# Clearing of the aggregate replicas moved into the edge phase, with a two-replica head for the scatter-adds, and reordered steps in the finish phase

A Trainium2 kernel in raw Bass, reviewed for correctness before it was run.

## The reference

~~~python
import numpy as np
import jax
import jax.numpy as jnp
def _softmax(x, axis=-1):
    return jax.nn.softmax(x, axis=axis)
def _gelu(x):
    return jax.nn.gelu(x, approximate=True)
def _silu(x):
    return jax.nn.silu(x)
def _sigmoid(x):
    return jax.nn.sigmoid(x)
def _layernorm(x, axis=-1, eps=1e-05):
    m = jnp.mean(x, axis=axis, keepdims=True)
    v = jnp.var(x, axis=axis, keepdims=True)
    return (x - m) / jnp.sqrt(v + eps)
def _scatter_add(tgt, idx, src, axis=0):
    return tgt.at[idx].add(src)
def _segment_sum(src, seg, n):
    return jax.ops.segment_sum(src, seg, n)
kernel_name = 'mk_gnn_resnorm_d1_gnn_r8_51b17e'
def setup_inputs(seed: int=0):
    np.random.seed(seed)
    _w = jnp.asarray
    def _rec_inputs():
        import jax
        import jax.numpy as jnp
        _gk = jax.random.key(seed)
        x = -8.776e-05 + 1 * jax.random.normal(jax.random.fold_in(_gk, 1), (12500, 128), jnp.float32)
        src = jax.random.randint(jax.random.fold_in(_gk, 2), (400000,), 0, 12500, jnp.int32)
        dst = jnp.minimum((12500 * jax.random.uniform(jax.random.fold_in(_gk, 3), (400000,)) ** 2.0).astype(jnp.int32), 99999)
        _o = jnp.argsort(dst, stable=True)
        src = src[_o]
        dst = dst[_o]
        edge_attr_20 = jax.random.uniform(jax.random.fold_in(_gk, 12), (400000, 20), jnp.float32, 0.0, 1)
        edge_weight = jax.random.uniform(jax.random.fold_in(_gk, 13), (400000,), jnp.float32, 0.0, 0.999998)
        return (x, src, dst, edge_attr_20, edge_weight)
    x, src, dst, edge_attr_20, edge_weight = _rec_inputs()
    def _L0_gnn_setup():
        import jax, jax.numpy as jnp
        import numpy as np
        import math
        LOG2 = math.log(2.0)
        def shifted_softplus(x):
            return jax.nn.softplus(x) - LOG2
        key = jax.random.key(seed)
        ks = jax.random.split(key, 12)
        n_atoms, n_pairs = (5000, 80000)
        d_basis, d_filt, n_rbf = (128, 128, 20)
        x = jax.random.normal(ks[0], (n_atoms, d_basis), dtype=jnp.float32)
        f_ij = jax.random.uniform(ks[1], (n_pairs, n_rbf), dtype=jnp.float32)
        idx_i = jax.random.randint(ks[2], (n_pairs,), 0, n_atoms)
        idx_j = jax.random.randint(ks[3], (n_pairs,), 0, n_atoms)
        rcut_ij = jax.random.uniform(ks[4], (n_pairs,), dtype=jnp.float32)
        s_in = 1.0 / math.sqrt(d_basis)
        s_f = 1.0 / math.sqrt(n_rbf)
        s_out = 1.0 / math.sqrt(d_filt)
        W_in = jax.random.uniform(ks[5], (d_filt, d_basis), minval=-s_in, maxval=s_in)
        b_in = jax.random.uniform(ks[6], (d_filt,), minval=-s_in, maxval=s_in)
        W_f = jax.random.uniform(ks[7], (d_filt, n_rbf), minval=-s_f, maxval=s_f)
        b_f = jax.random.uniform(ks[8], (d_filt,), minval=-s_f, maxval=s_f)
        W_out = jax.random.uniform(ks[9], (d_basis, d_filt), minval=-s_out, maxval=s_out)
        b_out = jax.random.uniform(ks[10], (d_basis,), minval=-s_out, maxval=s_out)
        return {'x': x, 'f_ij': f_ij, 'idx_i': idx_i, 'idx_j': idx_j, 'rcut_ij': rcut_ij, 'W_in': W_in, 'b_in': b_in, 'W_f': W_f, 'b_f': b_f, 'W_out': W_out, 'b_out': b_out}
    _L0_gnn_all = _L0_gnn_setup()
    _L0_gnn_in = {k: v for k, v in _L0_gnn_all.items() if k in ('W_in', 'b_in', 'W_f', 'b_f', 'W_out', 'b_out')}
    del _L0_gnn_all
    return {'x': x, 'src': src, 'dst': dst, 'edge_attr_20': edge_attr_20, 'edge_weight': edge_weight, 'L0_gnn_W_in': _L0_gnn_in['W_in'], 'L0_gnn_b_in': _L0_gnn_in['b_in'], 'L0_gnn_W_f': _L0_gnn_in['W_f'], 'L0_gnn_b_f': _L0_gnn_in['b_f'], 'L0_gnn_W_out': _L0_gnn_in['W_out'], 'L0_gnn_b_out': _L0_gnn_in['b_out']}
def reference(x, src, dst, edge_attr_20, edge_weight, L0_gnn_W_in, L0_gnn_b_in, L0_gnn_W_f, L0_gnn_b_f, L0_gnn_W_out, L0_gnn_b_out):
    import jax
    import jax.numpy as jnp
    def _L0_gnn_ref(x, f_ij, idx_i, idx_j, rcut_ij, W_in, b_in, W_f, b_f, W_out, b_out):
        import jax, jax.numpy as jnp
        import numpy as np
        import math
        LOG2 = math.log(2.0)
        def shifted_softplus(x):
            return jax.nn.softplus(x) - LOG2
        n_atoms = x.shape[0]
        h = x @ W_in.T + b_in
        Wij = shifted_softplus(f_ij @ W_f.T + b_f) * rcut_ij[:, None]
        x_ij = h[idx_j] * Wij
        agg = jax.ops.segment_sum(x_ij, idx_i, num_segments=n_atoms)
        return shifted_softplus(agg @ W_out.T + b_out)
    x = _layernorm(x + _L0_gnn_ref(x, edge_attr_20, src, dst, edge_weight, L0_gnn_W_in, L0_gnn_b_in, L0_gnn_W_f, L0_gnn_b_f, L0_gnn_W_out, L0_gnn_b_out), axis=-1)
    return x
_drawn_inputs = setup_inputs
def setup_inputs(seed=0):
    import zlib
    import numpy as np
    out = dict(_drawn_inputs(seed))
    spreads = {}
    factors = {}
    for name, (base, spread) in spreads.items():
        noise = np.random.default_rng([zlib.crc32(name.encode()), seed]).standard_normal(out[name].shape)
        drawn = base * np.exp(spread * noise) if base else spread * noise
        out[name] = jnp.asarray(drawn.astype(out[name].dtype))
    for name, factor in factors.items():
        out[name] = (out[name] * factor).astype(out[name].dtype)
    return out
~~~

## The kernel before

This version passed the check below.

Parts that the change does not touch are left out, as marked.

~~~python
from contextlib import ExitStack
import concourse.bass as bass
from concourse import mybir
ALU = mybir.AluOpType
ACT = mybir.ActivationFunctionType
AX_X = mybir.AxisListType.X
F32 = mybir.dt.float32
BF16 = mybir.dt.bfloat16
I32 = mybir.dt.int32
P = 128
QUAD = 4
QE = QUAD * P
GROUP = 2
GT = GROUP * QUAD
GE = GROUP * QE
REPLICAS = QUAD
EPS = 1e-5
C_SRC, C_WEIGHT, C_DUMMY, C_NODE = 0, GT, 2 * GT, 3 * GT
COLS = 3 * GT + 1
CREDIT = 4
HS = 5
def after(k):
    return k + CREDIT + 1
def quad_of(i, j):
    return i * (2 * GROUP) + j
def group_of(i, j):
    return i * 2 + j // GROUP
def prepare(nc, t):
    A_, S = t["dram"], t["sbuf"]
    cols_all, ident, tri = S["cols_all"], S["ident"], S["tri"]
    nodes_pad, tiles, groups = t["nodes_pad"], t["tiles"], t["groups"]
    blocks = -(-groups // P)
    hi_mask = (-(-t["nodes"] // P) * P - 1)
    hi_mask = (1 << hi_mask.bit_length()) - P
    nq = nodes_pad // QE
    passes = nq // HS
    NA = A_["w_fT"].shape[0]
    assert nq % HS == 0 and hi_mask < (1 << 15)
    with ExitStack() as ctx:
        def sb(name, shape, dt):
            return ctx.enter_context(nc.sbuf_tensor(f"{name}_sb", shape, dt))
        def sem(name):
            return ctx.enter_context(nc.semaphore(f"{name}_sem"))
# ... lines 44 to 53 left out
        least = sb("least", [P, blocks], F32)
        most = sb("most", [P, blocks], F32)
        span = sb("span", [P, blocks], F32)
        wide = sb("wide", [P, blocks], F32)
        wide_any = sb("wide_any", [P, 1], F32)
        base_int = sb("base_int", [P, blocks], I32)
        base_bc = sb("base_bc", [P, groups], I32)
        part_i = sb("part_i", [P, 1], I32)
        part = sb("part", [P, 1], F32)
        dummy = sb("dummy_row", [P, 1], F32)
        ones_col = sb("ones_col", [P, 1], F32)
        ones_sq = sb("ones_sq", [P, P], F32)
        zeros, zeroed = S["zeros"], t["zeroed"]
        xT = sb("xT", [P, HS, QE], F32)
        h_sb = sb("h_sb", [P, HS, QE], F32)
        w_in = sb("w_in", [P, P], F32)
        b_in = sb("b_in", [P, P], F32)
        h_ps = ctx.enter_context(nc.psum_tensor("h_ps", [P, HS, QE], F32))
        flag_ps = ctx.enter_context(nc.psum_tensor("flag_ps", [P, QE], F32))
        dstg_in, nat_in = sem("dstg_in"), sem("nat_in")
        col_in, w_in_sem, wts_in, tab_in = sem("col_in"), sem("w_in_sem"), sem("wts_in"), sem("tab_in")
        xT_in = [sem(f"xT_in{s}") for s in range(HS)]
        h_out = [sem(f"h_out{s}") for s in range(HS)]
        rows_out, base_out, base_in, basebc_in = (sem("rows_out"), sem("base_out"), sem("base_in"),
                                                  sem("basebc_in"))
        zeros_set, part_set, dummy_set = sem("zeros_set"), sem("part_set"), sem("dummy_set")
        lims_set, lims_done, span_done = (sem("lims_set"), sem("lims_done"),
                                                      sem("span_done"))
        base_done, flag_mm, flag_done, hi_masked = sem("base_done"), sem("flag_mm"), sem("flag_done"), sem("hi_masked")
        hi_done, lo_done, cols_set, h_mm, h_done = (sem("hi_done"), sem("lo_done"), sem("cols_set"), sem("h_mm"),
                                                    sem("h_done"))
        iota_done, sel_zero, sel_set = (sem("iota_done"), sem("sel_zero"),
                                                   sem("sel_set"))
        wf_zero, wf_in = sem("wf_zero"), sem("wf_in")
        masks_base, masks_done, weights_set = sem("masks_base"), sem("masks_done"), sem("weights_set")
        zeros_again = zeros[:].rearrange("p (a f) -> p a f", a=1).broadcast_to([P, 8, nodes_pad // 8])
        def agg_flat(r):
            return A_["agg"][r].rearrange("(p a) f -> p (a f)", p=P).rearrange("p (b c) -> p b c", b=8)
        block = ctx.enter_context(nc.Block())
        @block.sync
        def _(sp):
            for b in range(blocks):
                n = min(P, groups - b * P)
                sp.dma_start(dst_g[0:n, b, :], A_["dst_g"][b * P:b * P + n]).then_inc(dstg_in, 16)
            sp.dma_start(src_nat[:], A_["src_nat"]).then_inc(nat_in, 16)
            sp.dma_start(w_in[:], A_["w_inT"]).then_inc(wts_in, 16)
            sp.dma_start(b_in[:], A_["b_in"]).then_inc(wts_in, 16)
            def load_x(i, s, again):
                if again:
                    sp.wait_ge(h_mm, i * HS + (s + 1 - HS))
                sp.dma_start(xT[:, s, :], A_["xT"][:, bass.ds(i * (HS * QE) + s * QE, QE)]).then_inc(xT_in[s], 16)
            for s in range(HS):
                load_x(0, s, False)
            sp.dma_start(src_col[:], A_["src_col"]).then_inc(col_in, 16)
            sp.dma_start(w_col[:], A_["w_col"]).then_inc(w_in_sem, 16)
            sp.wait_ge(base_done, 1)
            for b in range(blocks):
                n = min(P, groups - b * P)
                sp.dma_start(A_["bases"][b * P:b * P + n], base_int[0:n, b:b + 1]).then_inc(base_out, 16)
            with sp.Fori(1, passes) as i:
                for s in range(HS):
                    load_x(i, s, True)
            sp.wait_ge(base_out, 16 * blocks)
            bases_row = A_["bases"].rearrange("g a -> a g")
            sp.dma_start(S["base_row"][:], bases_row[:, 0:groups]).then_inc(base_in, 16)
            sp.dma_start(base_bc[:], bases_row[:, 0:groups].broadcast_to([P, groups])).then_inc(basebc_in, 16)
            sp.wait_ge(wf_zero, 1)
            for q in range(QUAD):
                sl = slice(q * P, (q + 1) * P)
                sp.dma_start(S["w_f"][q * NA:(q + 1) * NA, sl], A_["w_fT"]).then_inc(wf_in, 16)
                sp.dma_start(S["w_f"][QUAD * NA:QUAD * NA + 1, sl], A_["b_f"]).then_inc(wf_in, 16)
            sp.dma_start(S["w_out"][:], A_["w_outT"]).then_inc(tab_in, 16)
            sp.dma_start(S["b_out"][:], A_["b_out"]).then_inc(tab_in, 16)
            sp.wait_ge(base_in, 16)
            sp.wait_ge(tab_in, 32)
            sp.wait_ge(wf_in, 32 * QUAD)
        @block.gpsimd
        def _(pool):
            nc.gpsimd.memset(zeros[:], 0.0).then_inc(zeros_set, 1)
            nc.gpsimd.iota(part_i[:], pattern=[[0, 1]], base=0, channel_multiplier=1).then_inc(iota_done, 1)
            nc.gpsimd.memset(ones_sq[:], 1.0).then_inc(masks_base, 1)
            pool.wait_ge(zeros_set, 1)
            for r in range(REPLICAS // 2):
                pool.dma_start(agg_flat(r), zeros_again).then_inc(zeroed[0], 16)
            pool.wait_ge(masks_base, 1)
            nc.gpsimd.affine_select(out=tri[:], in_=ones_sq[:], compare_op=ALU.is_ge, fill=0.0, base=0,
                                    pattern=[[-1, P]], channel_multiplier=1).then_inc(masks_done, 1)
            nc.gpsimd.affine_select(out=ident[:], in_=ones_sq[:], compare_op=ALU.is_equal, fill=0.0, base=0,
                                    pattern=[[-1, P]], channel_multiplier=1).then_inc(masks_done, 1)
            pool.wait_ge(w_in_sem, 16)
            nc.gpsimd.tensor_copy(cols_all[:, :, C_WEIGHT:C_WEIGHT + GT],
                                  w_col[:].rearrange("p (g t) -> p g t", t=GT)).then_inc(weights_set, 1)
            pool.wait_ge(weights_set, 1)
            pool.wait_ge(masks_done, 2)
        @block.scalar
        def _(act):
            def store_rows(r, half):
                act.dma_start(A_["rows"][r].rearrange("(p c) -> p c", p=P), half[:]).then_inc(rows_out, 16)
            def store_blocks(r, half):
                by_group = A_["rows"][r].rearrange("(g e) -> g e", e=GE)
                for b in range(blocks):
                    n = min(P, groups - b * P)
                    act.dma_start(by_group[b * P:b * P + n], half[0:n, b, :]).then_inc(rows_out, 16)
            for b in range(blocks):
                n = min(P, groups - b * P)
# ... lines 159 to 164 left out
            store_rows(0, src_hi)
            store_rows(1, src_lo)
            store_blocks(2, dst_hi)
            store_blocks(3, dst_lo)
            def store_h(i, s):
                act.wait_ge(h_done, i * HS + (s + 1))
                rows = A_["h"][bass.ds(i * (HS * QE) + s * QE, QE)].rearrange("(p t) f -> p (t f)", t=QUAD)
                act.dma_start(rows, h_sb[:, s, :]).then_inc(h_out[s], 16)
            with act.Fori(0, passes) as i:
                for s in range(HS):
                    store_h(i, s)
            act.wait_ge(zeros_set, 1)
            for r in range(REPLICAS // 2, REPLICAS):
                act.dma_start(agg_flat(r), zeros_again).then_inc(zeroed[1], 16)
            for s in range(HS):
                act.wait_ge(h_out[s], 16 * passes)
            act.wait_ge(rows_out, 32 * (blocks + 1))
        @block.tensor
        def _(pe):
            pe.wait_ge(wts_in, 32)
            def products(i, s, again):
                pe.wait_ge(xT_in[s], i * 16 + 16)
                if again:
                    pe.wait_ge(h_done, i * HS + (s + 1 - HS))
                x_s = xT[:, s, :].rearrange("k (p t) -> k p t", t=QUAD)
                for q in range(QUAD):
                    mm = nc.tensor.matmul(h_ps[:, s, q * P:(q + 1) * P], x_s[:, :, q], w_in[:], start=True, stop=True)
                mm.then_inc(h_mm, 1)
            for s in range(HS):
                products(0, s, False)
            with pe.Fori(1, passes) as i:
                for s in range(HS):
                    products(i, s, True)
            pe.wait_ge(span_done, 3)
            nc.tensor.matmul(flag_ps[0:1, 0:1], wide_any[:], ones_col[:], start=True, stop=True).then_inc(flag_mm, 1)
        @block.vector
        def _(dve):
# ... lines 202 to 205 left out
            nc.vector.memset(S["ones_row"][:], 1.0)
            nc.vector.memset(S["half"][:], 0.5)
            nc.vector.memset(S["minus_half"][:], -0.5)
            nc.vector.memset(S["attr"][:], 1.0)
# ... lines 210 to 223 left out
            dve.wait_ge(span_done, 1)
            nc.vector.tensor_scalar(wide[:], span[:], float(P - 1), None, ALU.is_gt).then_inc(span_done, 1)
            dve.wait_ge(span_done, 2)
            nc.vector.tensor_reduce(wide_any[:], wide[:], AX_X, ALU.add).then_inc(span_done, 1)
            for b in range(blocks):
                n = min(P, groups - b * P)
# ... lines 230 to 237 left out
            dve.wait_ge(nat_in, 16)
            nc.vector.tensor_scalar(src_hi_int[:], src_nat[:], hi_mask, None, ALU.bitwise_and).then_inc(hi_masked, 1)
            dve.wait_ge(hi_masked, blocks + 1)
            nc.vector.tensor_tensor(src_lo[:], src_nat[:], src_hi_int[:], ALU.subtract).then_inc(lo_done, 1)
            dve.wait_ge(iota_done, 1)
            nc.vector.tensor_copy(part[:], part_i[:]).then_inc(part_set, 1)
            dve.wait_ge(part_set, 1)
            nc.vector.tensor_scalar(dummy[:], part[:], float(t["nodes"]), None, ALU.add).then_inc(dummy_set, 1)
            def add_bias(i, s, again):
                dve.wait_ge(h_mm, i * HS + (s + 1))
                if again:
                    dve.wait_ge(h_out[s], i * 16)
                nc.vector.tensor_tensor(h_sb[:, s, :].rearrange("p (t f) -> p t f", t=QUAD),
                                        h_ps[:, s, :].rearrange("p (t f) -> p t f", t=QUAD),
                                        b_in[:].rearrange("p (a f) -> p a f", a=1).broadcast_to([P, QUAD, P]),
                                        ALU.add).then_inc(h_done, 1)
            dve.wait_ge(wts_in, 32)
            for s in range(HS):
# ... lines 256 to 263 left out
            nc.vector.tensor_scalar(cols_all[:, :, C_DUMMY:C_DUMMY + GT],
                                    src_col[:].rearrange("p (g t) -> p g t", t=GT), -1.0, dummy[:, 0:1],
                                    ALU.mult, ALU.add).then_inc(cols_set, 1)
            dve.wait_ge(flag_mm, 1)
            nc.vector.tensor_copy(S["flag"][:], flag_ps[0:1, 0:1]).then_inc(flag_done, 1)
            dve.wait_ge(basebc_in, 16)
            nc.vector.tensor_scalar(cols_all[:, :, C_NODE], base_bc[:], part[:, 0:1], None,
                                    ALU.add).then_inc(cols_set, 1)
            dve.wait_ge(cols_set, 3)
            dve.wait_ge(flag_done, 1)
            dve.wait_ge(sel_set, 1)
def edges(nc, t):
    A_, S = t["dram"], t["sbuf"]
# ... lines 277 to 282 left out
    with ExitStack() as ctx:
        def sb(name, shape, dt):
            return ctx.enter_context(nc.sbuf_tensor(f"{name}_sb", shape, dt))
        def psum(name, shape):
            return ctx.enter_context(nc.psum_tensor(name, shape, F32))
        def sem(name):
            return ctx.enter_context(nc.semaphore(f"{name}_sem"))
        attr = S["attr"]
        KA = attr.shape[0]
# ... lines 292 to 333 left out
        def both_ways(eng, body):
# ... lines 335 to 337 left out
            with eng.Else():
                body(False)
        def steps(eng, step, local, head=()):
            for j in head:
                step(0, j, local)
# ... lines 343 to 345 left out
            for j in range(rest):
                step(passes, j, local, last=True)
        def beyond(j, last):
            return last and j >= rest
        @block.sync
        def _(sp):
            def load(i, g, local):
# ... lines 353 to 356 left out
                sp.dma_start(attr[0:KA - 1, s, :], A_["attrT"][:, bass.ds(group * (GROUP * P), GROUP * P)]
                             ).then_inc(loads_in[s], 16)
                sp.dma_start(rows[:, s, :], A_["rows"][:, bass.ds(group * GE, GE)]).then_inc(loads_in[s], 16)
                if local:
                    sp.wait_ge(gather_done, after((group - 2) * GROUP + 1))
                    base = sp.value_load(S["base_row"][0:1, bass.ds(group, 1)], min_val=0, max_val=t["nodes"] - 1)
                    sp.dma_start(window[:, s, :], A_["h"][bass.ds(base, P)]).then_inc(loads_in[s], 16)
            def body(local):
                if not local:
                    sp.dma_start(dst_all[:], A_["dst_col"]).then_inc(dst_all_in, 16)
                with sp.Fori(0, passes) as i:
                    for g in range(2):
# ... lines 369 to 375 left out
        def _(pe):
            for s in (spread_done, gather_done, linear_done, sum_done):
                pe.sem_inc(s, CREDIT)
            def arrived(i, j, local):
                pe.wait_ge(loads_in[(j // GROUP) % 2], (i + (j // GROUP) // 2 + 1) * loads(local))
            def spread(i, j, local):
                k, g, e = quad_of(i, j), (j // GROUP) % 2, (j % GROUP) * QE
# ... lines 383 to 403 left out
            def merge_sources(i, j):
                k = quad_of(i, j)
                pe.wait_ge(merge_done, after(k))
                pe.wait_ge(msg_done, after(k))
                pe.wait_ge(stage_done, after(k - 2))
                for q in range(QUAD):
                    sl = slice(q * P, (q + 1) * P)
                    mm = nc.tensor.matmul(sum_ps[:, j % 2, sl], merge[:, j % 4, sl], msg[:, j % 2, sl],
                                          start=True, stop=True)
                mm.then_inc(sum_done, 1)
            def step(i, j, local, last=False):
                if local and not beyond(j + 1, last):
                    gather(i, j + 1, local)
# ... lines 417 to 427 left out
        def _(dve):
# ... lines 429 to 459 left out
            def targets_b(i, j):
                k, s, g, c = quad_of(i, j), j % 2, (j // GROUP) % 2, (j % GROUP) * QUAD
                dve.wait_ge(moved_done, after(k))
                dve.wait_ge(landed, after(k - 4) * QUAD)
                nc.vector.tensor_tensor(target[:, j % 4, :], moved[:, s, :], cols[:, g, C_SRC + c:C_SRC + c + QUAD],
                                        ALU.add).then_inc(target_done, 1)
            def softplus(i, j):
                k, s = quad_of(i, j), j % 2
                dve.wait_ge(log_done, after(k))
                dve.wait_ge(msg_done, after(k - 1))
                nc.vector.scalar_tensor_tensor(out=filt[:], in0=filt_ps[:, s, :], scalar=0.0, in1=logp[:, s, :],
                                               op0=ALU.max, op1=ALU.add).then_inc(filt_done, 1)
            def messages(i, j, local):
                k, s, g, c = quad_of(i, j), j % 2, (j // GROUP) % 2, (j % GROUP) * QUAD
# ... lines 474 to 485 left out
                ins.then_inc(msg_done, 1)
            def step(i, j, local, last=False):
                more = not beyond(j + 1, last)
                if more:
# ... lines 490 to 504 left out
        def _(act):
            for s in (size_done, exp_done, log_done, stage_done):
                act.sem_inc(s, CREDIT)
            def chain(i, j):
                k, s = quad_of(i, j), j % 2
# ... lines 510 to 516 left out
                act.wait_ge(filt_done, after(k - 2))
                nc.scalar.activation(logp[:, s, :], expo[:, s, :], ACT.Ln, bias=S["half"][:, 0:1],
                                     scale=0.5).then_inc(log_done, 1)
            def stage_sums(i, j):
                k = quad_of(i, j)
                act.wait_ge(sum_done, after(k))
                act.wait_ge(landed, after(k - 4) * QUAD)
                nc.scalar.copy(stage[:, j % 4, :], sum_ps[:, j % 2, :]).then_inc(stage_done, 1)
            def step(i, j, local, last=False):
                if not beyond(j + 1, last):
                    chain(i, j + 1)
                if j >= 0:
                    stage_sums(i, j)
            nc.scalar.preload_act_table_set("natural_log_exp_and_others")
            def load_x(q, n):
                act.dma_start(S["x_all"][0:n, bass.ds(q, 1), :].rearrange("p a f -> p (a f)"),
                              A_["x"][bass.ds(q * QE, n * QUAD)].rearrange("(p t) f -> p (t f)", t=QUAD)
                              ).then_inc(t["x_in"], 16)
            def body(local):
                full = t["nq"] - 1
                for j in range(-1, 4):
                    step(0, j, local)
                act.wait_ge(tail_zero, 1)
                load_x(full, t["tail"] // QUAD)
                with act.Fori(1, 1 + full) as i:
                    load_x(i - 1, P)
                    for j in range(4):
                        step(i, j, local)
                with act.Fori(1 + full, passes) as i:
                    for j in range(4):
                        step(i, j, local)
                for j in range(rest):
                    step(passes, j, local, last=True)
            both_ways(act, body)
        @block.gpsimd
        def _(pool):
            nc.gpsimd.memset(S["x_all"][:, t["nq"] - 1, :], 0.0).then_inc(tail_zero, 1)
            pool.sem_inc(landed, CREDIT * QUAD)
            def gather_rows(i, j):
                k, s, g, c = quad_of(i, j), j % 2, (j // GROUP) % 2, (j % GROUP) * QUAD
                pool.wait_ge(cols_done, after(group_of(i, j)))
                pool.wait_ge(msg_done, after(k - 2))
                pool.sem_inc(rows_asked, 1)
                for q in range(QUAD):
                    nc.gpsimd.indirect_dma_start(
                        gath[:, s, q * P:(q + 1) * P], None, A_["h"],
                        bass.IndirectOffsetOnAxis(ap=dst_i[:, g, c + q:c + q + 1], axis=0)).then_inc(gathered[s], 16)
            def add(i, j, first):
                k = quad_of(i, j)
                pool.wait_ge(target_done, after(k))
                pool.wait_ge(stage_done, after(k))
                for q in range(QUAD):
                    if not first:
                        pool.wait_ge(scattered[q], k * 16)
                        pool.sem_inc(landed, 1)
                    nc.gpsimd.indirect_dma_start(
                        A_["agg"][q], bass.IndirectOffsetOnAxis(ap=target[:, j % 4, q:q + 1], axis=0),
                        stage[:, j % 4, q * P:(q + 1) * P], None, compute_op=ALU.add).then_inc(scattered[q], 16)
            def step(i, j, local, last=False, first=False):
                if not local and not beyond(j + 1, last):
                    gather_rows(i, j + 1)
                add(i, j, first)
            def body(local):
                if not local:
                    gather_rows(0, 0)
                for half in t["zeroed"]:
                    pool.wait_ge(half, 16 * REPLICAS // 2)
                for j in range(4):
                    step(0, j, local, first=(j == 0))
                with pool.Fori(1, passes) as i:
                    for j in range(4):
                        step(i, j, local)
                for j in range(rest):
                    step(passes, j, local, last=True)
                for q in range(REPLICAS):
                    pool.wait_ge(scattered[q], 16 * quads)
            both_ways(pool, body)
def finish(nc, t):
    A_, S = t["dram"], t["sbuf"]
    ident = S["ident"]
    nq, tail = t["nq"], t["tail"]
    passes = (nq - 3) // 4
    rest = nq - 4 * passes
    with ExitStack() as ctx:
        def sb(name, shape, dt=F32):
            return ctx.enter_context(nc.sbuf_tensor(f"{name}_sb", shape, dt))
        def psum(name, shape):
            return ctx.enter_context(nc.psum_tensor(name, shape, F32))
        def sem(name):
            return ctx.enter_context(nc.semaphore(f"{name}_sem"))
        part_sum = sb("part_sum", [P, 4, REPLICAS, QE])
        pair_a = sb("pair_a", [P, 2, QE])
        pair_b = sb("pair_b", [P, 2, QE])
# ... lines 610 to 632 left out
        block = ctx.enter_context(nc.Block())
        def steps(eng, step, head=()):
            for j in head:
                step(0, j)
# ... lines 637 to 639 left out
            for j in range(rest):
                step(passes, j, last=True)
        def beyond(j, last):
            return last and j >= rest
        @block.sync
        def _(sp):
            def step(i, j, last=False):
                k, s = quad_of(i, j), j % 4
                sp.wait_ge(pair_done, after(k - 4))
# ... lines 649 to 652 left out
        @block.gpsimd
        def _(pool):
            for s in (pair_done, rstd_done):
                pool.sem_inc(s, CREDIT)
            def add_pair(i, j):
                k, s = quad_of(i, j), j % 4
                pool.wait_ge(parts_in[s], (i + j // 4 + 1) * (16 * REPLICAS))
                pool.wait_ge(turned, after(k - 2))
                nc.gpsimd.tensor_tensor(pair_a[:, j % 2, :], part_sum[:, s, 0, :], part_sum[:, s, 1, :], ALU.add)
                nc.gpsimd.tensor_tensor(pair_b[:, j % 2, :], part_sum[:, s, 2, :], part_sum[:, s, 3, :],
                                        ALU.add).then_inc(pair_done, 1)
            def step(i, j, last=False):
                if not beyond(j + 3, last):
                    add_pair(i, j + 3)
                k = quad_of(i, j)
                pool.wait_ge(varep_done, after(k))
                nc.gpsimd.tensor_tensor(rstd[:, j % 2, :], varep[:, j % 2, :], S["minus_half"][:],
                                        ALU.pow).then_inc(rstd_done, 1)
            for j in range(3):
                add_pair(0, j)
            steps(pool, step)
        @block.tensor
        def _(pe):
            for s in (turned, linear_done):
                pe.sem_inc(s, CREDIT)
            def turn(i, j):
                k, s = quad_of(i, j), j % 2
                pe.wait_ge(pair_done, after(k))
                pe.wait_ge(turned_sb, after(k - 2))
                for q in range(QUAD):
                    sl = slice(q * P, (q + 1) * P)
                    nc.tensor.matmul(aggT_ps[:, s, sl], pair_a[:, s, sl], ident[:], start=True, stop=False)
                    mm = nc.tensor.matmul(aggT_ps[:, s, sl], pair_b[:, s, sl], ident[:], start=False, stop=True)
                mm.then_inc(turned, 1)
            def linear(i, j):
                k, s = quad_of(i, j), j % 2
                pe.wait_ge(turned_sb, after(k))
                pe.wait_ge(soft_done, after(k - 2))
                for q in range(QUAD):
                    sl = slice(q * P, (q + 1) * P)
                    nc.tensor.matmul(out_ps[:, s, sl], aggT[:, s, sl], S["w_out"][:], start=True, stop=False)
                    mm = nc.tensor.matmul(out_ps[:, s, sl], S["ones_row"][:], S["b_out"][:], start=False, stop=True)
                mm.then_inc(linear_done, 1)
            def step(i, j, last=False):
                if j + 2 >= 0 and not beyond(j + 2, last):
                    linear(i, j + 2)
                if not beyond(j + 3, last):
                    turn(i, j + 3)
            steps(pe, step, head=(-3, -2, -1))
        @block.scalar
        def _(act):
            nc.scalar.preload_act_table_set("natural_log_exp_and_others")
            for s in (turned_sb, size_done, exp_done, log_done, norm_b_done):
                act.sem_inc(s, CREDIT)
            def copy_turned(i, j):
                k, s = quad_of(i, j), j % 2
                act.wait_ge(turned, after(k))
                act.wait_ge(linear_done, after(k - 2))
                nc.scalar.copy(aggT[:, s, :], aggT_ps[:, s, :]).then_inc(turned_sb, 1)
            def chain(i, j):
# ... lines 713 to 720 left out
                act.wait_ge(soft_done, after(k - 2))
                nc.scalar.activation(logp[:, s, :], expo[:, s, :], ACT.Ln, bias=S["half"][:, 0:1],
                                     scale=0.5).then_inc(log_done, 1)
            def normalise(i, j, again):
                k, s = quad_of(i, j), j % 2
                act.wait_ge(shift_done, after(k))
                if again:
                    act.wait_ge(stored[j % 4], (i + j // 4) * 16)
                for q in range(QUAD // 2, QUAD):
                    sl = slice(q * P, (q + 1) * P)
                    ins = nc.scalar.activation(normed[:, j % 4, sl], res[:, s, sl], ACT.Identity,
                                               bias=shift[:, s, q:q + 1], scale=rstd[:, s, q:q + 1])
                ins.then_inc(norm_b_done, 1)
            def store(i, j, last=False):
                k, s = quad_of(i, j), j % 4
                n = tail // QUAD if last and j == rest - 1 else P
                act.wait_ge(norm_done, after(k))
                act.wait_ge(norm_b_done, after(k))
                act.dma_start(A_["out"][bass.ds(k * QE, n * QUAD)].rearrange("(p t) f -> p (t f)", t=QUAD),
                              normed[0:n, s, :]).then_inc(stored[s], 16)
            def step(i, j, last=False, again=True):
                if j + 2 >= 0 and not beyond(j + 2, last):
                    chain(i, j + 2)
                if not beyond(j + 3, last):
                    copy_turned(i, j + 3)
                if j >= 0:
                    normalise(i, j, again)
                    store(i, j, last)
            for j in range(-3, 4):
                step(0, j, again=False)
            with act.Fori(1, passes) as i:
                for j in range(4):
                    step(i, j)
            for j in range(rest):
                step(passes, j, last=True)
            for s in range(4):
                act.wait_ge(stored[s], 16 * -(-(nq - s) // 4))
        @block.vector
        def _(dve):
            for s in (soft_done, res_done, stats_done, moments_done, varep_done, shift_done, norm_done):
                dve.sem_inc(s, CREDIT)
            def softplus(i, j):
                k, s = quad_of(i, j), j % 2
                dve.wait_ge(log_done, after(k))
                dve.wait_ge(res_done, after(k - 1))
                nc.vector.scalar_tensor_tensor(out=soft[:], in0=out_ps[:, s, :], scalar=0.0, in1=logp[:, s, :],
                                               op0=ALU.max, op1=ALU.add).then_inc(soft_done, 1)
            def residual(i, j):
                k, s = quad_of(i, j), j % 2
                dve.wait_ge(soft_done, after(k))
                dve.wait_ge(norm_b_done, after(k - 2))
                nc.vector.tensor_tensor(res[:, s, :], soft[:], S["x_all"][:, bass.ds(k, 1), :].rearrange(
                    "p a f -> p (a f)"), ALU.add).then_inc(res_done, 1)
                dve.wait_ge(res_done, after(k))
                for q in range(QUAD):
# ... lines 776 to 782 left out
                dve.wait_ge(moments_done, after(k))
                nc.vector.tensor_scalar(varep[:, s, :], moments[:, s, :, 1], EPS, None, ALU.add).then_inc(varep_done, 1)
            def normalise(i, j, again):
                k, s = quad_of(i, j), j % 2
                dve.wait_ge(rstd_done, after(k))
# ... lines 788 to 795 left out
                ins.then_inc(norm_done, 1)
            def step(i, j, last=False, again=True):
                more = not beyond(j + 1, last)
                if more:
                    softplus(i, j + 1)
                if more:
                    residual(i, j + 1)
                normalise(i, j, again)
            dve.wait_ge(t["x_in"], 16 * nq)
            softplus(0, 0)
            residual(0, 0)
            for j in range(4):
                step(0, j, again=False)
            with dve.Fori(1, passes) as i:
                for j in range(4):
                    step(i, j)
            for j in range(rest):
                step(passes, j, last=True)
def schnet_block(nc, xT, x, dst_g, src_nat, src_col, dst_col, w_col, attrT, w_inT, b_in, w_fT, b_f, w_outT,
                 b_out, out):
    nodes = x.shape[0]
    groups = dst_g.shape[0]
    edges_pad = groups * GE
    nodes_pad = xT.shape[1]
    KA = QUAD * w_fT.shape[0] + 1
    assert nodes_pad >= nodes + P
    nq = -(-nodes // QE)
    tail = nodes - (nq - 1) * QE
    assert tail % QUAD == 0
    with ExitStack() as ctx:
        def sb(name, shape, dt=F32):
            return ctx.enter_context(nc.sbuf_tensor(f"{name}_sb", shape, dt))
        dram = dict(xT=xT, x=x, dst_g=dst_g, src_nat=src_nat, src_col=src_col, dst_col=dst_col,
                    w_col=w_col, attrT=attrT, w_inT=w_inT, b_in=b_in, w_fT=w_fT, b_f=b_f, w_outT=w_outT, b_out=b_out, out=out)
        zeroed = [ctx.enter_context(nc.semaphore(f"zeroed_{queue}_sem")) for queue in ("pool", "act")]
        x_in = ctx.enter_context(nc.semaphore("x_in_sem"))
        dram["h"] = nc.dram_tensor("h", (nodes_pad, P), F32, kind="Internal").ap()
        dram["rows"] = nc.dram_tensor("index_rows", (4, edges_pad), BF16, kind="Internal").ap()
        dram["bases"] = nc.dram_tensor("bases", (-(-groups // P) * P, 1), I32, kind="Internal").ap()
        dram["agg"] = [nc.dram_tensor(f"agg{r}", (nodes_pad, P), F32, kind="Internal").ap() for r in range(REPLICAS)]
        sbuf = dict(
            cols_all=sb("cols_all", [P, groups, COLS]),
            dst_all=sb("dst_all", [P, groups * GT], I32),
            attr=sb("attr", [KA, 2, GROUP * P]),
            ident=sb("ident", [P, P]),
            tri=sb("tri", [P, P]),
            w_f=sb("w_f", [KA, QE]),
            w_out=sb("w_out", [P, P]),
            b_out=sb("b_out", [1, P]),
            ones_row=sb("ones_row", [1, P]),
            zeros=sb("zeros", [P, nodes_pad // 8]),
            half=sb("half", [P, 1]),
            minus_half=sb("minus_half", [P, QUAD]),
            sel_src=sb("sel_src", [4, P], BF16),
# ... lines 850 to 852 left out
        )
        t = dict(dram=dram, sbuf=sbuf, nodes=nodes, nodes_pad=nodes_pad, groups=groups, tiles=groups * GT,
                 zeroed=zeroed, nq=nq, tail=tail, x_in=x_in)
        prepare(nc, t)
        sbuf["x_all"] = sb("x_all", [P, nq, QE])
        edges(nc, t)
        finish(nc, t)
def layouts(x, src, dst, edge_attr_20, edge_weight, L0_gnn_W_in, L0_gnn_b_in, L0_gnn_W_f, L0_gnn_b_f, L0_gnn_W_out,
# ... lines 861 to 871 left out
    return {
# ... lines 873 to 881 left out
        "b_in": c(np.tile(np.asarray(L0_gnn_b_in)[None, :], (P, 1))),
# ... lines 883 to 887 left out
def kernel(**inputs):
# ... lines 889 to 892 left out
    args = [nc.dram_tensor(n, a.shape, mybir.dt.from_np(a.dtype), kind="ExternalInput").ap() for n, a in arrays.items()]
    out = nc.dram_tensor("out", inputs["x"].shape, F32, kind="ExternalOutput").ap()
# ... lines 895 to 897 left out
~~~

## The change

The kernel zeroes four DRAM replicas of the aggregate before scatter-adding messages into them. This version clears only replica 0 during preparation. Replicas 1 to 3 are cleared from the Activation queue while the first edge quads run, and those four quads scatter into replicas 0 and 1 alone, so the edge phase starts without waiting for all the zeroing. In the finish phase, the transposing products and their copies go ahead of the linear layer and softplus of the preceding quad, so the pipeline is fed earlier.

~~~diff
--- before.py
+++ after.py
@@ -24,8 +24,13 @@
 def quad_of(i, j):
     return i * (2 * GROUP) + j
 def group_of(i, j):
     return i * 2 + j // GROUP
+def clear_replica(queue, t, r):
+    zeros, nodes_pad = t["sbuf"]["zeros"], t["nodes_pad"]
+    flat = t["dram"]["agg"][r].rearrange("(p a) f -> p (a f)", p=P).rearrange("p (b c) -> p b c", b=8)
+    again = zeros[:].rearrange("p (a f) -> p a f", a=1).broadcast_to([P, 8, nodes_pad // 8])
+    queue.dma_start(flat, again).then_inc(t["zeroed"][r], 16)
 def prepare(nc, t):
     A_, S = t["dram"], t["sbuf"]
     cols_all, ident, tri = S["cols_all"], S["ident"], S["tri"]
     nodes_pad, tiles, groups = t["nodes_pad"], t["tiles"], t["groups"]
@@ -62,9 +67,9 @@
         part = sb("part", [P, 1], F32)
         dummy = sb("dummy_row", [P, 1], F32)
         ones_col = sb("ones_col", [P, 1], F32)
         ones_sq = sb("ones_sq", [P, P], F32)
-        zeros, zeroed = S["zeros"], t["zeroed"]
+        zeros = S["zeros"]
         xT = sb("xT", [P, HS, QE], F32)
         h_sb = sb("h_sb", [P, HS, QE], F32)
         w_in = sb("w_in", [P, P], F32)
         b_in = sb("b_in", [P, P], F32)
@@ -85,11 +90,8 @@
         iota_done, sel_zero, sel_set = (sem("iota_done"), sem("sel_zero"),
                                                    sem("sel_set"))
         wf_zero, wf_in = sem("wf_zero"), sem("wf_in")
         masks_base, masks_done, weights_set = sem("masks_base"), sem("masks_done"), sem("weights_set")
-        zeros_again = zeros[:].rearrange("p (a f) -> p a f", a=1).broadcast_to([P, 8, nodes_pad // 8])
-        def agg_flat(r):
-            return A_["agg"][r].rearrange("(p a) f -> p (a f)", p=P).rearrange("p (b c) -> p b c", b=8)
         block = ctx.enter_context(nc.Block())
         @block.sync
         def _(sp):
             for b in range(blocks):
@@ -132,10 +134,9 @@
             nc.gpsimd.memset(zeros[:], 0.0).then_inc(zeros_set, 1)
             nc.gpsimd.iota(part_i[:], pattern=[[0, 1]], base=0, channel_multiplier=1).then_inc(iota_done, 1)
             nc.gpsimd.memset(ones_sq[:], 1.0).then_inc(masks_base, 1)
             pool.wait_ge(zeros_set, 1)
-            for r in range(REPLICAS // 2):
-                pool.dma_start(agg_flat(r), zeros_again).then_inc(zeroed[0], 16)
+            clear_replica(pool, t, 0)
             pool.wait_ge(masks_base, 1)
             nc.gpsimd.affine_select(out=tri[:], in_=ones_sq[:], compare_op=ALU.is_ge, fill=0.0, base=0,
                                     pattern=[[-1, P]], channel_multiplier=1).then_inc(masks_done, 1)
             nc.gpsimd.affine_select(out=ident[:], in_=ones_sq[:], compare_op=ALU.is_equal, fill=0.0, base=0,
@@ -173,10 +174,8 @@
             with act.Fori(0, passes) as i:
                 for s in range(HS):
                     store_h(i, s)
             act.wait_ge(zeros_set, 1)
-            for r in range(REPLICAS // 2, REPLICAS):
-                act.dma_start(agg_flat(r), zeros_again).then_inc(zeroed[1], 16)
             for s in range(HS):
                 act.wait_ge(h_out[s], 16 * passes)
             act.wait_ge(rows_out, 32 * (blocks + 1))
         @block.tensor
@@ -533,10 +532,14 @@
                               A_["x"][bass.ds(q * QE, n * QUAD)].rearrange("(p t) f -> p (t f)", t=QUAD)
                               ).then_inc(t["x_in"], 16)
             def body(local):
                 full = t["nq"] - 1
+                act.wait_ge(loads_in[0], 16)
+                clear_replica(act, t, 1)
                 for j in range(-1, 4):
                     step(0, j, local)
+                    if j in (0, 2):
+                        clear_replica(act, t, 2 + j // 2)
                 act.wait_ge(tail_zero, 1)
                 load_x(full, t["tail"] // QUAD)
                 with act.Fori(1, 1 + full) as i:
                     load_x(i - 1, P)
@@ -551,8 +554,10 @@
         @block.gpsimd
         def _(pool):
             nc.gpsimd.memset(S["x_all"][:, t["nq"] - 1, :], 0.0).then_inc(tail_zero, 1)
             pool.sem_inc(landed, CREDIT * QUAD)
+            for r in (2, 3):
+                pool.sem_inc(scattered[r], 4 * 16)
             def gather_rows(i, j):
                 k, s, g, c = quad_of(i, j), j % 2, (j // GROUP) % 2, (j % GROUP) * QUAD
                 pool.wait_ge(cols_done, after(group_of(i, j)))
                 pool.wait_ge(msg_done, after(k - 2))
@@ -560,37 +565,53 @@
                 for q in range(QUAD):
                     nc.gpsimd.indirect_dma_start(
                         gath[:, s, q * P:(q + 1) * P], None, A_["h"],
                         bass.IndirectOffsetOnAxis(ap=dst_i[:, g, c + q:c + q + 1], axis=0)).then_inc(gathered[s], 16)
-            def add(i, j, first):
+            def add_tile(j, q, r):
+                nc.gpsimd.indirect_dma_start(
+                    A_["agg"][r], bass.IndirectOffsetOnAxis(ap=target[:, j % 4, q:q + 1], axis=0),
+                    stage[:, j % 4, q * P:(q + 1) * P], None, compute_op=ALU.add).then_inc(scattered[r], 16)
+            def add_head(j):
+                pool.wait_ge(target_done, after(j))
+                pool.wait_ge(stage_done, after(j))
+                for q in range(QUAD):
+                    r, before = q % 2, (j * QUAD + q) // 2
+                    if before:
+                        pool.wait_ge(scattered[r], before * 16)
+                    else:
+                        pool.wait_ge(t["zeroed"][r], 16)
+                    if j:
+                        pool.sem_inc(landed, 1)
+                    add_tile(j, q, r)
+            def add(i, j):
                 k = quad_of(i, j)
                 pool.wait_ge(target_done, after(k))
                 pool.wait_ge(stage_done, after(k))
                 for q in range(QUAD):
-                    if not first:
-                        pool.wait_ge(scattered[q], k * 16)
-                        pool.sem_inc(landed, 1)
-                    nc.gpsimd.indirect_dma_start(
-                        A_["agg"][q], bass.IndirectOffsetOnAxis(ap=target[:, j % 4, q:q + 1], axis=0),
-                        stage[:, j % 4, q * P:(q + 1) * P], None, compute_op=ALU.add).then_inc(scattered[q], 16)
-            def step(i, j, local, last=False, first=False):
+                    pool.wait_ge(scattered[q], (k + (4 if q < 2 else 0)) * 16)
+                    pool.sem_inc(landed, 1)
+                    add_tile(j, q, q)
+            def step(i, j, local, last=False, head=False):
                 if not local and not beyond(j + 1, last):
                     gather_rows(i, j + 1)
-                add(i, j, first)
+                if head:
+                    add_head(j)
+                else:
+                    add(i, j)
             def body(local):
                 if not local:
                     gather_rows(0, 0)
-                for half in t["zeroed"]:
-                    pool.wait_ge(half, 16 * REPLICAS // 2)
                 for j in range(4):
-                    step(0, j, local, first=(j == 0))
+                    step(0, j, local, head=True)
+                for r in (2, 3):
+                    pool.wait_ge(t["zeroed"][r], 16)
                 with pool.Fori(1, passes) as i:
                     for j in range(4):
                         step(i, j, local)
                 for j in range(rest):
                     step(passes, j, local, last=True)
                 for q in range(REPLICAS):
-                    pool.wait_ge(scattered[q], 16 * quads)
+                    pool.wait_ge(scattered[q], (quads + (4 if q < 2 else 0)) * 16)
             both_ways(pool, body)
 def finish(nc, t):
     A_, S = t["dram"], t["sbuf"]
     ident = S["ident"]
@@ -693,12 +714,12 @@
                     nc.tensor.matmul(out_ps[:, s, sl], aggT[:, s, sl], S["w_out"][:], start=True, stop=False)
                     mm = nc.tensor.matmul(out_ps[:, s, sl], S["ones_row"][:], S["b_out"][:], start=False, stop=True)
                 mm.then_inc(linear_done, 1)
             def step(i, j, last=False):
+                if not beyond(j + 3, last):
+                    turn(i, j + 3)
                 if j + 2 >= 0 and not beyond(j + 2, last):
                     linear(i, j + 2)
-                if not beyond(j + 3, last):
-                    turn(i, j + 3)
             steps(pe, step, head=(-3, -2, -1))
         @block.scalar
         def _(act):
             nc.scalar.preload_act_table_set("natural_log_exp_and_others")
@@ -738,12 +759,12 @@
                 act.wait_ge(norm_b_done, after(k))
                 act.dma_start(A_["out"][bass.ds(k * QE, n * QUAD)].rearrange("(p t) f -> p (t f)", t=QUAD),
                               normed[0:n, s, :]).then_inc(stored[s], 16)
             def step(i, j, last=False, again=True):
+                if not beyond(j + 3, last):
+                    copy_turned(i, j + 3)
                 if j + 2 >= 0 and not beyond(j + 2, last):
                     chain(i, j + 2)
-                if not beyond(j + 3, last):
-                    copy_turned(i, j + 3)
                 if j >= 0:
                     normalise(i, j, again)
                     store(i, j, last)
             for j in range(-3, 4):
@@ -826,9 +847,9 @@
         def sb(name, shape, dt=F32):
             return ctx.enter_context(nc.sbuf_tensor(f"{name}_sb", shape, dt))
         dram = dict(xT=xT, x=x, dst_g=dst_g, src_nat=src_nat, src_col=src_col, dst_col=dst_col,
                     w_col=w_col, attrT=attrT, w_inT=w_inT, b_in=b_in, w_fT=w_fT, b_f=b_f, w_outT=w_outT, b_out=b_out, out=out)
-        zeroed = [ctx.enter_context(nc.semaphore(f"zeroed_{queue}_sem")) for queue in ("pool", "act")]
+        zeroed = [ctx.enter_context(nc.semaphore(f"zeroed{r}_sem")) for r in range(REPLICAS)]
         x_in = ctx.enter_context(nc.semaphore("x_in_sem"))
         dram["h"] = nc.dram_tensor("h", (nodes_pad, P), F32, kind="Internal").ap()
         dram["rows"] = nc.dram_tensor("index_rows", (4, edges_pad), BF16, kind="Internal").ap()
         dram["bases"] = nc.dram_tensor("bases", (-(-groups // P) * P, 1), I32, kind="Internal").ap()
~~~

## The check

The check is the build for the chip, then a run in the instruction-level simulator with its race detector on. The run must end, and the outputs must be finite and agree with the reference within bounds. The ways it can end:

A. it passes
B. a data race: two accesses to the same memory (SBUF, PSUM or DRAM) that nothing orders, a PSUM bank conflict among them
C. a semaphore race: a wait that different increments can meet, or an increment or clear that is not ordered with a wait and can change what the wait sees
D. deadlock or hang: instructions wait on each other for ever, whether the build finds the cycle, the simulator stops, or the run times out
E. NaN or inf turns up in an output or on the way
F. wrong values: finite, but they differ from the reference by more than the check allows
G. a read of memory that was never written or still holds another tile's data, or an access out of bounds
H. the build refuses the kernel: no space, an operand or instruction that the hardware rules do not allow, or a check of the builder such as low-precision accumulation
I. the chip stops the program with an error

## The review, before the run

**Zeroing against scatter.** `zeros` is set by Pool in `prepare`. Activation still executes `act.wait_ge(zeros_set, 1)` there, so its later clears read a written tile, and `zeros` lives in the outer context. Replicas 0 and 1 are guarded by `pool.wait_ge(t["zeroed"][r], 16)` when `before` is 0 (j=0, q=0 and 1). Replicas 2 and 3 are guarded before `Fori(1, passes)`. Each `zeroed[r]` gets exactly one DMA, so 16 is unambiguous. Safe.

**Serial adds per replica.** Head tile t = 4j+q goes to replica q%2 and waits for `before` = t//2 completions: 0,0,1,1 for j=0, then 2,2,3,3. The head leaves 8 tiles on each of replicas 0 and 1. Quad 4 waits for (4+4)·16 = 128 on those and 64 on replicas 2 and 3, which the seed of `4 * 16` supplies. The final waits are (quads+4)·16 and quads·16. Counts agree.

**`landed`.** Consumers of quad k need 4(k+1), with a credit of 16, so tiles through quad k-4 must have landed. In the head the wait at tile t proves tiles through t-2, while `landed` claims only tiles through t-4. In quad 4, q=2 and q=3 pass on the seed, but the tiles they claim (14 and 15) are on replicas 0 and 1, already waited for at q=0 and q=1. `stage` and `target` reuse is safe.

**Deadlock in edges.** Pool's first quad needs `zeroed[1]`. That needs the first SP load, which waits for nothing from Pool or Activation. Clears 2 and 3 follow Activation steps 0 and 2, which need `landed` of at most 12, below the credit. No cycle.

**Finish reorder.** `turn(k+3)` needs `pair_done(k+3)` and `turned_sb(k+1)`. `linear(k+2)` needs `turned_sb(k+2)`, which Activation gives at the start of step k-1, and `soft_done(k)`. `copy_turned(k+3)` needs `linear_done(k+1)`, issued in PE step k-1. `add_pair(k+3)` needs `turned(k+1)` and comes after `rstd(k-1)`. All edges point backwards, the head included. The slot guards on `aggT_ps`, `aggT` and `out_ps` are unchanged, so no new bank conflict or stale read.

**Values and shapes.** The head only changes which replica receives a tile, and finish sums all four. The clear uses the same access patterns as before.

**Semaphore discipline: the least trusted place.** `act.wait_ge(loads_in[0], 16)` is new. One `load` posts at least two DMAs on `loads_in[s]`: `attr` with +16 and `rows` with +16, plus `window` with +16 on the local path. PE waits for whole multiples of `loads(local)`. The new wait asks for 16 out of 32 or 48, with the DMAs in flight together.

It can be met by `attr`, by `rows`, or by part of each. The Trainium skill's DMA page says completion is not FIFO per issuing engine and an intermediate count does not tell which bytes landed. No data depends on this wait, which only delays the clear, but a detector that demands one determined set of increments per wait should report it. Every other DMA wait visible here is on a total or on a semaphore with one DMA outstanding.

**Second semaphore doubt.** `pool.sem_inc(scattered[r], 4 * 16)` mixes an engine increment into a DMA semaphore. The same page advises a dedicated semaphore that is 0 at first DMA use. Here the seed precedes both the waits and the DMAs in Pool's own order, so the counts are determined. This is a second worry.

A 28%, B 4%, C 58%, D 4%, E 0.5%, F 2%, G 1%, H 2%, I 0.5%.

Forecast: C

## The result

The version failed with a semaphore race.

~~~text
SemaphoreRace: Activation (I-1378) waits for semaphore $149 loads_in0_sem >= 16, which can be met by SP (I-485) (incremented it to 16) and also by SP (I-509) (incremented it to 48): on hardware the wait may pass after either.
~~~

## The repair

A later version passed the same check. Against the failing version:

~~~diff
--- before.py
+++ after.py
@@ -527,19 +527,19 @@
                 if j >= 0:
                     stage_sums(i, j)
             nc.scalar.preload_act_table_set("natural_log_exp_and_others")
             def load_x(q, n):
                 act.dma_start(S["x_all"][0:n, bass.ds(q, 1), :].rearrange("p a f -> p (a f)"),
                               A_["x"][bass.ds(q * QE, n * QUAD)].rearrange("(p t) f -> p (t f)", t=QUAD)
                               ).then_inc(t["x_in"], 16)
             def body(local):
                 full = t["nq"] - 1
-                act.wait_ge(loads_in[0], 16)
+                act.wait_ge(loads_in[0], loads(local))
                 clear_replica(act, t, 1)
                 for j in range(-1, 4):
                     step(0, j, local)
                     if j in (0, 2):
                         clear_replica(act, t, 2 + j // 2)
                 act.wait_ge(tail_zero, 1)
                 load_x(full, t["tail"] // QUAD)
                 with act.Fori(1, 1 + full) as i:
                     load_x(i - 1, P)
@@ -549,20 +549,18 @@
                     for j in range(4):
                         step(i, j, local)
                 for j in range(rest):
                     step(passes, j, local, last=True)
             both_ways(act, body)
         @block.gpsimd
         def _(pool):
             nc.gpsimd.memset(S["x_all"][:, t["nq"] - 1, :], 0.0).then_inc(tail_zero, 1)
             pool.sem_inc(landed, CREDIT * QUAD)
-            for r in (2, 3):
-                pool.sem_inc(scattered[r], 4 * 16)
             def gather_rows(i, j):
                 k, s, g, c = quad_of(i, j), j % 2, (j // GROUP) % 2, (j % GROUP) * QUAD
                 pool.wait_ge(cols_done, after(group_of(i, j)))
                 pool.wait_ge(msg_done, after(k - 2))
                 pool.sem_inc(rows_asked, 1)
                 for q in range(QUAD):
                     nc.gpsimd.indirect_dma_start(
                         gath[:, s, q * P:(q + 1) * P], None, A_["h"],
                         bass.IndirectOffsetOnAxis(ap=dst_i[:, g, c + q:c + q + 1], axis=0)).then_inc(gathered[s], 16)
@@ -576,47 +574,52 @@
                 for q in range(QUAD):
                     r, before = q % 2, (j * QUAD + q) // 2
                     if before:
                         pool.wait_ge(scattered[r], before * 16)
                     else:
                         pool.wait_ge(t["zeroed"][r], 16)
                     if j:
                         pool.sem_inc(landed, 1)
                     add_tile(j, q, r)
-            def add(i, j):
+            def adds_before(k, r):
+                return k + 4 if r < 2 else k - 4
+            def add(i, j, new):
                 k = quad_of(i, j)
                 pool.wait_ge(target_done, after(k))
                 pool.wait_ge(stage_done, after(k))
                 for q in range(QUAD):
-                    pool.wait_ge(scattered[q], (k + (4 if q < 2 else 0)) * 16)
+                    if new and q >= 2:
+                        pool.wait_ge(t["zeroed"][q], 16)
+                    else:
+                        pool.wait_ge(scattered[q], adds_before(k, q) * 16)
                     pool.sem_inc(landed, 1)
                     add_tile(j, q, q)
-            def step(i, j, local, last=False, head=False):
+            def step(i, j, local, last=False, head=False, new=False):
                 if not local and not beyond(j + 1, last):
                     gather_rows(i, j + 1)
                 if head:
                     add_head(j)
                 else:
-                    add(i, j)
+                    add(i, j, new)
             def body(local):
                 if not local:
                     gather_rows(0, 0)
                 for j in range(4):
                     step(0, j, local, head=True)
-                for r in (2, 3):
-                    pool.wait_ge(t["zeroed"][r], 16)
-                with pool.Fori(1, passes) as i:
+                for j in range(4):
+                    step(1, j, local, new=(j == 0))
+                with pool.Fori(2, passes) as i:
                     for j in range(4):
                         step(i, j, local)
                 for j in range(rest):
                     step(passes, j, local, last=True)
                 for q in range(REPLICAS):
-                    pool.wait_ge(scattered[q], (quads + (4 if q < 2 else 0)) * 16)
+                    pool.wait_ge(scattered[q], adds_before(quads, q) * 16)
             both_ways(pool, body)
 def finish(nc, t):
     A_, S = t["dram"], t["sbuf"]
     ident = S["ident"]
     nq, tail = t["nq"], t["tail"]
     passes = (nq - 3) // 4
     rest = nq - 4 * passes
     with ExitStack() as ctx:
         def sb(name, shape, dt=F32):
~~~

## Which parts matter

Each of these was run through the same check:

- only the part of the repair at lines 558 to 559 (from `for r in (2, 3):`) of the failing version: failed with a semaphore race, as before
- the repair without its part at lines 536 to 536 (from `act.wait_ge(loads_in[0], 16)`) of the failing version: failed with a semaphore race, as before
- the repair without its part at lines 605 to 613 (from `for r in (2, 3):`) of the failing version: deadlocked ("DeadlockException: Deadlock detected! / simulate(): machine quiescent with 5 timeline(s) still parked — deadlock: /   core 0 I-2172: parked on SemWait { wait: SyncWait { sync_type: semaphore, id: 155, ant_name: Some("scattered2_sem"), wait_mode: sem_ge_imm, wait_value: Some(12512), wait_reg: None }, receive_overhead_ns: 8 }")

## Why

The faulty line is `act.wait_ge(loads_in[0], 16)`, placed before `clear_replica(act, t, 1)` in the edge phase. It is meant to hold the clear back until the first edge load has made progress.

One call of SP's `load` puts several DMAs on the same semaphore. The `attr` copy adds 16 and the `rows` copy adds 16. On the local path the `window` copy adds another 16. The printed code waits for none of these DMAs to complete between issuing them. The only printed wait inside `load` is on `gather_done`: for group 0 it asks `after(-3)` = 2, and PE's credit of 4 meets that.

The semaphore therefore climbs to 32 or 48 while the new wait asks for only 16. Any one of the DMAs can supply those 16. The tool names two: SP (I-485), which brought the value to 16, and SP (I-509), which brought it to 48. Nothing orders the first completion before the other, so which DMA releases Activation is undetermined.

The value 48 fits the third DMA of the local path. The inputs point the same way. `dst` is sorted and drawn as 12500·u², so at least about 16 edges per node are expected, and a 1024-edge group spans at most about 64 nodes, under the limit of 128. The message does not say which copy is I-485 and which is I-509. The lines that choose the path are left out.

The part of the repair that removes this is `act.wait_ge(loads_in[0], loads(local))`. PE already uses the same quantity as one load's total in `arrived`. With the whole total required, no single DMA of the first load can meet the wait by itself. This cures the wait rather than hiding it, since the release condition now has one meaning. The repair without this part still failed with a semaphore race.

The rest of the repair removes the seed `pool.sem_inc(scattered[r], 4 * 16)`, recounts, and unrolls the first loop pass so that the first adds on replicas 2 and 3 wait on `zeroed` themselves. Removing the seed alone failed as before, so that alone is not the cure.

The recount belongs with the seed's removal. The repair without lines 605 to 613 deadlocks at `scattered2_sem`, value 12512. That is 782·16, so `quads` is 782. Replica 2 receives only 782 − 4 = 778 scatters, or 12448, because the head sends it none and the seed is gone. The old final wait `(quads + 0)·16` is thus 64 too high. Replicas 0 and 1 receive 8 + 778 = 786 and pass their waits first, so Pool parks on replica 2 after its last add, with no increment left to come.

The two-replica head, `clear_replica` and the reordered finish steps stay in the passing version.

Two things are unsettled. No run changes line 536 alone; whether that would be enough is not shown. Whether the seed would draw a report of its own is also not shown.

## On a chip

Probably only the checker objects to this wait. The clear reads `zeros`, which Activation has already waited for through `zeros_set`, and PE takes the loaded tiles under its own full-count wait, so an early or late release shifts only the timing of the clear and of what comes behind it. This rests on the printed code; the Trainium skill's DMA page adds that an intermediate count does not say which bytes have landed, which would matter if the wait guarded data. The seed is a separate matter: it leaves `scattered` for replicas 2 and 3 above 0 at its first DMA use, against a rule on the same page, and what that does on a chip is not shown. No chip run is shown.

## The review in hindsight

The review was right. The deciding step was to count the increments behind the new wait: "The new wait asks for 16 out of 32 or 48, with the DMAs in flight together." It then separated harm to data from the determinacy of the wait, and held that the second would be reported even though "No data depends on this wait".

The second doubt, the seed on `scattered`, was ranked lower; removing it alone left a semaphore race, as before. They do not show whether it would pass once the first wait is repaired. The arithmetic on the seeded counts is consistent with the deadlock that appears when the seed goes and the final wait keeps its old count.

## What to carry to other kernels

When a wait is added on an existing DMA semaphore, list every DMA that increments it and may be in flight together, then ask for the running total through the end of that batch. A smaller threshold can be reported as a race, as here, even when the wait only paces work and guards no data. When a semaphore's seed is removed, recount every wait on it through to the last one: here a final wait left 64 too high deadlocked the kernel.
